# adaLN transformer block with quantized attention and ternary feed-forward weights

A Trainium2 kernel in raw Bass, and a series of changes to it. Each change is traced through the code, then its result is given.

The kernel handles `PAIRS` pairs of batch elements; the eight PSUM banks of 512 columns fix `DC` at 2, `T` at 512, `TC` at 4 and `D` at 256. Before and during the first `CUT` = 11 head slots the sync engine streams 38 weight blocks (codes and scales) and the feed-forward pieces, while the GpSimd, scalar and vector engines turn them into hi and lo tiles or ternary values, the latter kept in DRAM. The tensor engine runs projections, scores, transposes and the products with v one head per slot; the other engines do softmax and the hi/lo splits. Later slots, except the last pair's from `CUT` on, run in a `Fori` that overlaps one pair's tail with the next pair's heads. Buffers sit at hand-chosen SBUF offsets, several sharing bytes, and counting semaphores alone order the engines.

## The inputs

The reference program's inputs, by name, type and shape:

~~~text
L0_attn_x: float32 [16, 256, 256]
L0_attn_wq_codes: float32 [256, 2048]
L0_attn_wq_scales: float32 [8, 2048]
L0_attn_bq: float32 [2048]
L0_attn_wk_codes: float32 [256, 2048]
L0_attn_wk_scales: float32 [8, 2048]
L0_attn_bk: float32 [2048]
L0_attn_wv_codes: float32 [256, 2048]
L0_attn_wv_scales: float32 [8, 2048]
L0_attn_bv: float32 [2048]
L0_attn_wo_codes: float32 [2048, 256]
L0_attn_wo_scales: float32 [64, 256]
L0_attn_bo: float32 [256]
L0_ffn_W_fc: float32 [1024, 256]
L0_ffn_W_proj: float32 [256, 1024]
L0_c: float32 [16, 256]
L0_wmod: float32 [256, 1536]
~~~

## The kernel

This version passes the check below. Parts that the changes do not touch are left out, as marked.

~~~python
from contextlib import ExitStack
import numpy as np
import concourse.bass as bass
from concourse import mybir
F32 = mybir.dt.float32
F32R = mybir.dt.float32r
BF16 = mybir.dt.bfloat16
ALU = mybir.AluOpType
ACT = mybir.ActivationFunctionType
AX = mybir.AxisListType
P = 128
SA, CA1, GA, SB, CB1, GB, GABO = range(7)
NMOD = 7
def build_adaln_block(nc, x, wq_codes, wq_scales, bq, wk_codes, wk_scales, bk, wv_codes, wv_scales, bv,
                      wo_codes, wo_scales, bo, w_fc, w_proj, c, wmod, out):
    B, S, D = x.shape
    FEAT = wq_codes.shape[1]
    HD = 128
    H = FEAT // HD
    HID = w_fc.shape[0]
    BLOCK = D // wq_scales.shape[0]
    GROUP = 64
    DC = D // P
    NB = 2
    PAIRS = B // NB
    T = NB * S
    TC = T // P
    QC = S // P
    HC = HID // P
    VG = 2
    LN_EPS = 1e-5
    RMS_EPS = float(np.finfo(np.float32).eps)
    CUT = 11
    WB = 512
    NST = 4
    NSQ = 4
    NFW = 3
    TP = 2 * HID * D // P // WB
    ctx = ExitStack()
    with ctx:
        base = (int(nc.sbuf_base) + 31) // 32 * 32
        top = [base]
        def at(name, shape, dt, offset):
            return nc.alloc_sbuf_tensor_at(name, shape, dt, offset=offset)
        def room(nbytes):
            offset = top[0]
            top[0] += (nbytes + 31) // 32 * 32
            assert top[0] <= nc.sbuf_usable_end, (top[0], nc.sbuf_usable_end)
            return offset
        def own(name, shape, dt):
            return at(name, shape, dt, room(int(np.prod(shape[1:])) * (2 if dt == BF16 else 4)))
        wq = [own(f"wq_{p}", [P, DC, FEAT], F32R) for p in ("hi", "lo")]
        wk = [own(f"wk_{p}", [P, DC, FEAT], F32R) for p in ("hi", "lo")]
        wv = [own(f"wv_{p}", [P, DC, FEAT], F32R) for p in ("hi", "lo")]
        wo = [own(f"wo_{p}", [P, H, D], F32R) for p in ("hi", "lo")]
        att0 = top[0]
        v_at = top[0]
        v = [own(f"v_{p}", [P, 2, TC, VG * HD], F32R) for p in ("hi", "lo")]
        hT = [own(f"hT_{p}", [P, DC, T], F32R) for p in ("hi", "lo")]
        qT = [own(f"qT_{p}", [P, T], F32R) for p in ("hi", "lo")]
        kT = [own(f"kT_{p}", [P, T], F32R) for p in ("hi", "lo")]
        pT0 = top[0]
        pT = [[own(f"pT_{p}{s}", [P, T], F32R) for s in range(NB)] for p in ("hi", "lo")]
        prob = [own(f"prob{s}", [P, QC, S], F32) for s in range(NB)]
        oT_at = top[0]
        oT = [own(f"oT_{p}", [P, T], F32R) for p in ("hi", "lo")]
        xin_at = room(TC * D * 4)
        x_in = at("x_in", [P, TC, D], F32, xin_at)
        vecT = at("vecT", [P, DC, T], F32, xin_at)
        h4 = [at(f"h4_{b}", [P, T], F32, xin_at + b * T * 4) for b in range(2)]
        ffn0 = top[0]
        x_res = own("x_res", [P, TC, D], F32)
        h2T = [own(f"h2T_{p}", [P, DC, T], F32R) for p in ("hi", "lo")]
        sq_at = top[0]
        sq = [own(f"sq{b}", [P, T], F32) for b in range(2)]
        lnT = at("lnT", [P, DC, T], F32, sq_at)
# ... lines 77 to 79 left out
        pj_c = [own(f"pj_c{b}", [P, D], F32R) for b in range(NFW)]
        ffn_end = top[0]
        ident = own("ident", [P, P], F32)
        wait_here = own("wait_here", [P, 2], F32)
# ... lines 84 to 100 left out
        def over(name, shape, dt):
            offset = after[0]
            after[0] += (int(np.prod(shape[1:])) * (2 if dt == BF16 else 4) + 31) // 32 * 32
            assert after[0] <= ffn_end
            return at(name, shape, dt, offset)
        w_stage = [over(f"w_stage{b}", [P, WB], F32) for b in range(NST - 1)]
        s_stage = [over(f"s_stage{b}", [P, WB], F32) for b in range(NST - 1)]
        w_stage.append(at(f"w_stage{NST - 1}", [P, WB], F32, xin_at))
        s_stage.append(at(f"s_stage{NST - 1}", [P, WB], F32, xin_at + WB * 4))
        wmod_at = after[0]
        NG = WB // GROUP
        tern = [over(f"tern{b}", [P, WB], F32) for b in range(2)]
        tern_bf = over("tern_bf", [P, WB], BF16)
        tern_sg = over("tern_sg", [P, WB], F32)
        tern_q = over("tern_q", [P, WB], F32)
        tsum = over("tsum", [P, NG], F32)
        tscb = over("tscb", [P, NG], BF16)
        tsc = over("tsc", [P, NG], F32)
        tcut = over("tcut", [P, NG], F32)
        ternT = over("ternT", [P, WB], F32)
        M1 = 2 * D
        wmod1 = [at(f"wmod1_{k}", [P, M1], F32, wmod_at + k * M1 * 4) for k in range(DC)]
        wmod2 = [at(f"wmod2_{k}", [P, 6 * D - M1], F32, wmod_at + DC * M1 * 4 + k * (6 * D - M1) * 4)
                 for k in range(DC)]
        assert wmod_at + DC * 6 * D * 4 <= ffn_end
        c_t = at("c_t", [B, D], F32, pT0)
        c_e = at("c_e", [B, D], F32, pT0 + D * 4)
        c_s = at("c_s", [B, D], F32, pT0 + 2 * D * 4)
        cT = at("cT", [P, DC, B], F32, pT0 + 3 * D * 4)
        first_at = pT0 + 4 * D * 4
        W0_BYTES = VG * HD * 4
        first_at = [first_at + 2 * j * W0_BYTES for j in range(3 * DC)]
        assert first_at[-1] + 2 * W0_BYTES <= xin_at
        V_BYTES = TC * VG * HD * 4
        first_at += [v_at + (2 * part + 1) * V_BYTES + 2 * j * W0_BYTES
                     for part in range(2) for j in range(V_BYTES // (2 * W0_BYTES))]
        EARLY = len(first_at)
        w_first = [at(f"w_first{j}", [P, VG * HD], F32, first_at[j]) for j in range(EARLY)]
        s_first = [at(f"s_first{j}", [P, VG * HD], F32, first_at[j] + W0_BYTES) for j in range(EARLY)]
        def bank(name):
            return ctx.enter_context(nc.psum_tensor(name, [P, 512], F32))
        y_ps = [bank(f"y_ps{d}") for d in range(DC)]
        a_ps, b_ps = bank("a_ps"), bank("b_ps")
        s_ps = [bank(f"s_ps{s}") for s in range(NB)]
        t_ps = bank("t_ps")
        o_ps = bank("o_ps")
        fc_dram = nc.dram_tensor("fc_dram", (HC, P, DC * P), F32, kind="Internal").ap()
        pj_dram = nc.dram_tensor("pj_dram", (HC, P, D), F32, kind="Internal").ap()
        def sem(name):
            return ctx.enter_context(nc.semaphore(name))
        small_in = sem("small_in"); x0_in = sem("x0_in"); wmod1_in = sem("wmod1_in"); wmod2_in = sem("wmod2_in"); c_in = sem("c_in")
        w_first_in = [sem(f"w_first_in{j}") for j in range(EARLY)]; q_prod = sem("q_prod")
        tern_in = [sem(f"tern_in{b}") for b in range(2)]; w_in = [sem(f"w_in{b}") for b in range(NST)]
        const_set = sem("const_set"); ident_set = sem("ident_set")
        cexp = sem("cexp"); csilu = sem("csilu"); cT_ps_ready = sem("cT_ps_ready"); cT_ready = sem("cT_ready")
        mod_ps_ready = sem("mod_ps_ready"); mod2_ps_ready = sem("mod2_ps_ready"); mod_set = sem("mod_set")
        bq_set = sem("bq_set")
        t_bf = sem("t_bf"); t_dve = sem("t_dve"); t_sg = sem("t_sg"); t_abs = sem("t_abs"); t_q = sem("t_q")
        t_sc = sem("t_sc"); t_gt = sem("t_gt"); t_tr = sem("t_tr")
        t_ev = sem("t_ev"); t_out = sem("t_out")
        w_prod = sem("w_prod"); w_hi = sem("w_hi"); w_lo = sem("w_lo")
        q_ready = sem("q_ready"); k_ready = sem("k_ready"); v_ready = sem("v_ready")
        q_hi = sem("q_hi"); q_lo = sem("q_lo"); k_hi = sem("k_hi"); k_lo = sem("k_lo")
        v_hi = sem("v_hi"); v_lo = sem("v_lo")
        scores_ready = sem("scores_ready"); max_ready = sem("max_ready"); exp_done = sem("exp_done")
        inv_ready = sem("inv_ready"); norm_done = sem("norm_done")
        pT_ready = sem("pT_ready"); pT_hi = sem("pT_hi"); pT_lo = sem("pT_lo")
        o_ready = sem("o_ready"); o_hi = sem("o_hi"); o_lo = sem("o_lo")
        wo_done = sem("wo_done")
        xin_loaded = sem("xin_loaded"); xres_loaded = sem("xres_loaded")
        ln_self = [sem(f"ln_self{k}") for k in range(3)]
# ... lines 172 to 176 left out
        ln_f32 = [[sem(f"ln_f32{k}_{d}") for d in range(DC)] for k in range(2)]
        ln_lo = [sem(f"ln_lo{k}") for k in range(2)]
        modl_set = sem("modl_set"); mody_set = sem("mody_set")
        yT_act = sem("yT_act"); yT_dve = sem("yT_dve"); ytr_ready = sem("ytr_ready"); x1_done = sem("x1_done")
# ... lines 181 to 189 left out
        def wait(eng, semaphore, value):
            if isinstance(value, int) and value <= 0:
                return
            eng.wait_ge(semaphore, value)
        mats = {"q": (wq_codes, wq_scales, wq), "k": (wk_codes, wk_scales, wk), "v": (wv_codes, wv_scales, wv)}
        HB = WB // D
        W0 = VG * HD
        def blocks_of(c0, width):
            return [(m, d, c0, width) for m in "qkv" for d in range(DC)]
        def blocks_o(h0, h1):
            return [("o", 0, h, WB) for h in range(h0, h1, HB)]
        blocks = blocks_of(0, W0)
        FIRST = len(blocks)
        blocks += blocks_of(W0, W0) + blocks_o(0, 2)
        blocks += blocks_of(WB, WB) + blocks_o(2, 4)
        blocks += blocks_of(2 * WB, WB)[0:3] + blocks_o(4, 6) + blocks_of(2 * WB, WB)[3:6] + blocks_o(6, 8)
        blocks += blocks_of(3 * WB, WB)[0:3] + blocks_o(8, 10) + blocks_of(3 * WB, WB)[3:6] + blocks_o(10, 16)
        per_slot = [6, 3, 4, 3, 3, 3, 2, 2, 2, 2, 2]
        assert len(per_slot) == CUT and FIRST + sum(per_slot) == len(blocks)
        jobs = [list(range(FIRST + sum(per_slot[:h]), FIRST + sum(per_slot[:h + 1]))) for h in range(CUT)]
        dmas = [1 + HB if m == "o" else 2 for m, _, _, _ in blocks]
        def blocks_until(m, h):
            cols = HB if m == "o" else None
            return max(j for j, (mm, _, c0, width) in enumerate(blocks)
                       if mm == m and (c0 <= h < c0 + cols if cols else c0 <= h * HD < c0 + width)) + 1
        def stage(j):
            if j < EARLY:
                return w_first[j], s_first[j], w_first_in[j], 16 * dmas[j]
            b = (j - EARLY) % NST
            return w_stage[b], s_stage[b], w_in[b], 16 * sum(dmas[EARLY + b:j + 1:NST])
        def tern_source(k):
            if k < TP // 2:
                return w_fc.rearrange("(c p) n -> p c n", p=P)[:, 2 * k:2 * k + 2, :]
            k -= TP // 2
            return w_proj.rearrange("(r p) n -> p r n", p=P)[:, :, 2 * k * P:(2 * k + 2) * P]
        def weight_tile(part, m, d, c0, width):
            if m == "o":
                return wo[part][:, c0:c0 + HB, :]
            return mats[m][2][part][:, d, c0:c0 + width]
        def staged(t, m, width):
            return t[:, :].rearrange("p (h n) -> p h n", n=D) if m == "o" else t[:, 0:width]
        block = ctx.enter_context(nc.Block())
        @block.sync
        def _(sp):
            sp.dma_start(c_t[:, :], c).then_inc(c_in, 16)
            sp.dma_start(x_in[:, :, :], x_pairs[0]).then_inc(xin_loaded, 16)
            for k in range(DC):
                sp.dma_start(wmod1[k][:, :], wmod[k * P:(k + 1) * P, 0:M1]).then_inc(wmod1_in, 16)
            def load_block(j):
                m, d, c0, width = blocks[j]
                w_tile, s_tile, loaded, _ = stage(j)
                if j >= EARLY + NST:
                    sp.wait_ge(w_lo, j - NST + 1)
                elif j == EARLY + NST - 1:
                    sp.wait_ge(ln_lo[0], DC)
                if m == "o":
                    sp.dma_start(staged(w_tile, m, width),
                                 wo_codes.rearrange("(h p) n -> p h n", p=P)[:, c0:c0 + HB, :]).then_inc(loaded, 16)
                    for h in range(HB):
                        src = wo_scales.rearrange("(h g) n -> g h n", g=P // BLOCK)[:, c0 + h, :]
                        sp.dma_start(s_tile[:, h * D:(h + 1) * D], src.unsqueeze(1).to_broadcast(
                            [P // BLOCK, BLOCK, D])).then_inc(loaded, 16)
                else:
                    codes, scales, _ = mats[m]
                    sp.dma_start(w_tile[:, 0:width], codes[d * P:(d + 1) * P, c0:c0 + width]).then_inc(loaded, 16)
                    src = scales[d * (P // BLOCK):(d + 1) * (P // BLOCK), c0:c0 + width]
                    sp.dma_start(s_tile[:, 0:width], src.unsqueeze(1).to_broadcast(
                        [P // BLOCK, BLOCK, width])).then_inc(loaded, 16)
            for j in range(EARLY + NST):
                load_block(j)
                if j == FIRST - 1:
                    for t, src in ((bqs, bq), (bks, bk), (bvs, bv), (bos, bo)):
                        with nc.allow_non_contiguous_dma("biases by head"):
                            sp.dma_start(t[:, :], src.rearrange("(h p) -> p h", p=P)).then_inc(small_in, 16)
            for h in range(CUT):
                for j in jobs[h]:
                    if j >= EARLY + NST:
                        load_block(j)
                if h == 0:
                    for k in range(DC):
                        sp.dma_start(wmod2[k][:, :], wmod[k * P:(k + 1) * P, M1:]).then_inc(wmod2_in, 16)
                k = h - 1
                if 0 <= k < TP:
                    if k < 2:
                        sp.wait_ge(mod2_ps_ready, 1)
                    else:
                        sp.wait_ge(t_bf, k - 1)
                    sp.dma_start(tern[k % 2][:, :].rearrange("p (r n) -> p r n", r=2),
                                 tern_source(k)).then_inc(tern_in[k % 2], 16)
                k = h - 3
                if 0 <= k < TP:
                    sp.wait_ge(t_ev, k + 1)
                    dst, n = (fc_dram, k) if k < TP // 2 else (pj_dram, k - TP // 2)
                    sp.dma_start(dst[2 * n:2 * n + 2].rearrange("c p n -> p c n"),
                                 ternT[:, :].rearrange("p (c n) -> p c n", c=2)).then_inc(t_out, 16)
            def load_x_res(p):
                sp.dma_start(x_res[:, :, :], x_pairs[p]).then_inc(xres_loaded, 16)
            def load_x_in(p):
                sp.wait_ge(lnT_ready[0], DC * p)
                sp.dma_start(x_in[:, :, :], x_pairs[p]).then_inc(xin_loaded, 16)
            def load_ffn(p):
                def load_fc(n):
                    b = n % NFW
                    if n >= NFW:
                        sp.wait_ge(f1_ready, HC * p + n - NFW + 1)
                    sp.dma_start(fc_c[b][:, :, :].bitcast(F32).rearrange("p d n -> p (d n)"),
                                 fc_dram[n]).then_inc(fc_in[b], 16)
# ... lines 297 to 307 left out
            def store(p):
                sp.wait_ge(out_ready, 2 * (p + 1))
                sp.dma_start(out_pairs[p], x_res[:, :, :]).then_inc(out_stored, 16)
                sp.wait_ge(out_stored, 16 * (p + 1))
# ... lines 312 to 323 left out
        def _(pool):
# ... lines 325 to 327 left out
            pool.wait_ge(const_set, 3)
            pool.affine_select(out=ident[:, :], in_=ident[:, :], compare_op=ALU.not_equal, fill=1.0, base=0,
                               pattern=[[-1, P]], channel_multiplier=1).then_inc(ident_set, 1)
            def product(j):
# ... lines 332 to 336 left out
            def rstd_of(k, count):
                pool.wait_ge(var_ready[k], count)
                pool.tensor_tensor(rstd[k][:, :], veps[k][:, :], neg_half[:, :], ALU.pow).then_inc(rstd_ready[k], 1)
            def ternary(k):
                g = tern_sg[:, :].rearrange("p (g n) -> p g n", n=GROUP)
                pool.wait_ge(t_sg, k + 1)
                pool.wait_ge(t_sc, k + 1)
                pool.tensor_tensor(g, g, tsc[:, :].unsqueeze(2).to_broadcast([P, NG, GROUP]),
                                   ALU.mult).then_inc(t_q, 1)
                pool.wait_ge(t_gt, k + 1)
                pool.wait_ge(t_q, 2 * k + 1)
                pool.tensor_tensor(tern_q[:, :], tern_q[:, :], tern_sg[:, :], ALU.mult).then_inc(t_q, 1)
            rstd_of(0, 1)
            for j in range(DC, FIRST):
                product(j)
            def slot(N0, h):
                for s in range(NB):
                    pool.wait_ge(inv_ready, NB * (N0 + h) + s + 1)
                    pool.tensor_tensor(prob[s][:, :, :], prob[s][:, :, :],
                                       row_inv[:, s, :].unsqueeze(2).to_broadcast([P, QC, S]),
                                       ALU.mult).then_inc(norm_done, 1)
# ... lines 358 to 366 left out
            for h in range(CUT):
                slot(0, h)
                if 0 <= h - 2 < TP:
                    ternary(h - 2)
# ... lines 371 to 373 left out
            with pool.Fori(0, PAIRS - 1) as i:
                for h in range(CUT, H + CUT):
# ... lines 376 to 379 left out
                    if h == H + 4:
                        rstd_of(1, i + 1)
                    slot(H * i, h)
                    if h == H + 8:
                        rstd_of(2, i + 1)
            for h in range(CUT, H):
                slot(H * (PAIRS - 1), h)
            rstd_of(1, PAIRS)
            ffn(PAIRS - 1)
            rstd_of(2, PAIRS)
        @block.scalar
        def _(act):
            act.wait_ge(c_in, 16)
            act.activation(c_e[:, :], c_t[:, :], ACT.Exp, scale=-1.0).then_inc(cexp, 1)
            def split_weights(j):
                m, d, c0, width = blocks[j]
                if j < DC:
                    act.wait_ge(q_prod, j + 1)
                else:
                    act.wait_ge(w_prod, j - DC + 1)
                act.activation(weight_tile(0, m, d, c0, width), staged(stage(j)[0], m, width), ACT.Copy,
                               scale=HD ** -0.5 if m == "q" else 1.0).then_inc(w_hi, 1)
            def ternary(k):
                act.wait_ge(tern_in[k % 2], 16 * (k // 2 + 1))
                wait(act, t_q, 2 * k)
                wait(act, t_gt, k)
                act.activation(tern_bf[:, :], tern[k % 2][:, :], ACT.Copy).then_inc(t_bf, 1)
            def ternary_sign(k):
                act.wait_ge(t_bf, k + 1)
                act.activation(tern_sg[:, :], tern_bf[:, :], ACT.Sign).then_inc(t_sg, 1)
            def ternary_size(k):
                wait(act, t_tr, k)
                act.activation(tern_q[:, :], tern_bf[:, :], ACT.Abs).then_inc(t_abs, 1)
            def ln_T_f32(k, p, d, ps, tile):
                mod_tile, mod_ready, scale_row, bias_row = ((mod_ln1, modl_set, CA1, SA),
                                                            (mod_y, mody_set, CB1, SB))[k]
                act.wait_ge(lnT_ready[k], DC * p + d + 1)
                act.wait_ge(mod_ready, p + 1)
                for s in range(NB):
                    e = act.activation(tile[:, d, s * S:(s + 1) * S], ps[:, s * S:(s + 1) * S], ACT.Identity,
                                       scale=mod_tile[:, scale_row * DC + d, s:s + 1],
                                       bias=mod_tile[:, bias_row * DC + d, s:s + 1])
                e.then_inc(ln_f32[k][d], 1)
            def ln_T_hi(k, p, d, tile, dst):
                act.wait_ge(ln_f32[k][d], p + 1)
                act.activation(dst[0][:, d, :], tile[:, d, :], ACT.Copy).then_inc(ln_hi[k], 1)
            def ln1_T_hi(p):
                wait(act, v_ready, H * p)
                wait(act, k_ready, H * p)
                for d in range(DC):
                    ln_T_hi(0, p, d, lnT if type(p) is not int else vecT, hT)
            def split_q(N0, h):
                act.wait_ge(q_ready, N0 + h + 1)
                wait(act, scores_ready, NB * (N0 + h))
                act.activation(qT[0][:, :], a_ps[:, :], ACT.Identity,
                               bias=bqs[:, h % H:h % H + 1]).then_inc(q_hi, 1)
            def split_k(N0, h):
                act.wait_ge(k_ready, N0 + h + 1)
                act.activation(kT[0][:, :], b_ps[:, :], ACT.Identity,
                               bias=bks[:, h % H:h % H + 1]).then_inc(k_hi, 1)
            def split_v(N0, m):
                act.wait_ge(v_ready, N0 + m + 1)
                wait(act, o_ready, NB * (N0 + m // 2 * 2 - 3) + m % 2 + 1)
                act.activation(v[0][:, (m // 2) % 2, (m % 2) * QC:(m % 2 + 1) * QC, :],
                               a_ps[:, :].rearrange("p (t n) -> p t n", t=QC), ACT.Copy).then_inc(v_hi, 1)
            def split_o(N0, h):
                act.wait_ge(o_ready, NB * (N0 + h) + 2)
                wait(act, wo_done, N0 + h)
                act.activation(oT[0][:, :], o_ps[:, :], ACT.Identity,
                               bias=bvs[:, h % H:h % H + 1]).then_inc(o_hi, 1)
            def split_p(N0, h, s):
                act.wait_ge(pT_ready, NB * (N0 + h) + s + 1)
                wait(act, o_ready, NB * (N0 + h - 1) + s + 1)
                act.activation(pT[0][s][:, :], t_ps[:, :], ACT.Copy).then_inc(pT_hi, 1)
            def softmax_exp(N0, h, s):
# ... lines 455 to 459 left out
                e.then_inc(exp_done, 1)
            def slot(N0, h, fill=True, first=None, second=None, gap=None):
                if fill:
                    split_v(N0, h)
                if h >= 2:
                    split_o(N0, h - 2)
                if first:
                    first()
                if gap:
                    gap(0)
                if h >= 1:
                    split_p(N0, h - 1, 0)
                if gap:
                    gap(1)
                if fill:
                    softmax_exp(N0, h, 0)
                if gap:
                    gap(2)
                if second:
                    second()
                if h >= 1:
                    split_p(N0, h - 1, 1)
                if fill:
                    softmax_exp(N0, h, 1)
            def after_y(p, ln1_count):
                act.wait_ge(wo_done, H * (p + 1))
                act.wait_ge(mody_set, p + 1)
                act.wait_ge(ln_lo[0], DC * ln1_count)
                for s in range(NB):
                    act.activation(vecT[:, 0, s * S:(s + 1) * S], y_ps[0][:, s * S:(s + 1) * S], ACT.Identity,
                                   scale=mod_y[:, GA * DC, s:s + 1],
                                   bias=mod_y[:, GABO * DC, s:s + 1]).then_inc(yT_act, 1)
            def ffn(p, projected):
                def relu(n):
# ... lines 494 to 499 left out
                    act.activation(sq[n % NSQ][:, :], s_ps[n % 2][:, :], ACT.Relu).then_inc(relu_done, 1)
                act.wait_ge(ln_lo[1], DC * (p + 1))
                def hi(n):
                    act.wait_ge(sq_done, HC * p + n + 1)
# ... lines 504 to 570 left out
        def _(dve):
            dve.wait_ge(cexp, 1)
            dve.tensor_scalar(c_e[:, :], c_e[:, :], 1.0, None, ALU.add).then_inc(csilu, 1)
            dve.wait_ge(csilu, 1)
            dve.reciprocal(c_s[:, :], c_e[:, :]).then_inc(csilu, 1)
# ... lines 576 to 579 left out
            def ln_stats(k, p, tile, ts):
                for t in ts:
                    dve.bn_stats(stats[k][:, t, :], tile[:, t, :]).then_inc(ln_self[k], 1)
            def ln_var(k, p):
# ... lines 584 to 587 left out
                dve.wait_ge(ln_self[k], (2 * TC) * (p + 1))
                dve.tensor_scalar(veps[k][:, :], mv[k][:, :, 1], LN_EPS, None, ALU.add).then_inc(var_ready[k], 1)
            def ln_apply(k, p, tile, dst, ts):
                dve.wait_ge(rstd_ready[k], p + 1)
# ... lines 592 to 595 left out
            HALVES = (range(0, TC // 2), range(TC // 2, TC))
# ... lines 597 to 611 left out
            def copy_mod(dst, p):
                return dve.tensor_copy(dst[:, :, :], mod[:, p, :, :])
# ... lines 614 to 625 left out
            def second_modulation():
# ... lines 627 to 636 left out
                for k in (GB, GA):
# ... lines 638 to 640 left out
                    dve.wait_ge(mod_set, n_set + 1)
                    dve.tensor_scalar(sign, sign, -1.0, None, ALU.add).then_inc(mod_set, 1)
                    dve.wait_ge(mod_set, n_set + 2)
                    dve.tensor_tensor(g, g, sign, ALU.mult).then_inc(mod_set, 1)
# ... lines 645 to 655 left out
            def ternary_scale(k):
                dve.wait_ge(t_bf, k + 1)
                dve.tensor_reduce(tsum[:, :], tern_bf[:, :].rearrange("p (g n) -> p g n", n=GROUP), AX.X, ALU.add,
                                  apply_absolute_value=True).then_inc(t_dve, 1)
                dve.wait_ge(t_dve, 3 * k + 1)
                dve.tensor_scalar(tscb[:, :], tsum[:, :], 1.0 / GROUP, None, ALU.mult).then_inc(t_dve, 1)
                dve.wait_ge(t_dve, 3 * k + 2)
                wait(dve, t_q, 2 * k)
                dve.tensor_scalar(tsc[:, :], tscb[:, :], float(np.float32(1.0011717677116394e-08)), None,
                                  ALU.max).then_inc(t_sc, 1)
                dve.wait_ge(t_sc, k + 1)
                dve.tensor_scalar(tcut[:, :], tsc[:, :], 257.0 / 512.0, None, ALU.mult).then_inc(t_dve, 1)
            def ternary_cut(k):
                dve.wait_ge(t_dve, 3 * k + 3)
# ... lines 670 to 673 left out
            def ternary_out(k):
                dve.wait_ge(t_tr, k + 1)
                wait(dve, t_out, 16 * k)
                dve.tensor_copy(ternT[:, :], b_ps[:, :]).then_inc(t_ev, 1)
# ... lines 678 to 687 left out
            def ln_T_lo(k, p, d, tile, dst):
                dve.wait_ge(ln_hi[k], DC * p + d + 1)
                dve.tensor_tensor(dst[1][:, d, :], tile[:, d, :], dst[0][:, d, :].bitcast(F32),
                                  ALU.subtract).then_inc(ln_lo[k], 1)
            def split_q(N0, h):
                dve.wait_ge(q_hi, N0 + h + 1)
                dve.scalar_tensor_tensor(qT[1][:, :], a_ps[:, :], bqs[:, h % H:h % H + 1], qT[0][:, :].bitcast(F32),
                                         ALU.add, ALU.subtract).then_inc(q_lo, 1)
            def split_k(N0, h):
                dve.wait_ge(k_hi, N0 + h + 1)
                dve.scalar_tensor_tensor(kT[1][:, :], b_ps[:, :], bks[:, h % H:h % H + 1], kT[0][:, :].bitcast(F32),
                                         ALU.add, ALU.subtract).then_inc(k_lo, 1)
            def split_v(N0, m):
                dve.wait_ge(v_hi, N0 + m + 1)
                half = slice((m % 2) * QC, (m % 2 + 1) * QC)
                dve.tensor_tensor(v[1][:, (m // 2) % 2, half, :], a_ps[:, :].rearrange("p (t n) -> p t n", t=QC),
                                  v[0][:, (m // 2) % 2, half, :].bitcast(F32), ALU.subtract).then_inc(v_lo, 1)
            def split_o(N0, h):
                dve.wait_ge(o_hi, N0 + h + 1)
                dve.scalar_tensor_tensor(oT[1][:, :], o_ps[:, :], bvs[:, h % H:h % H + 1], oT[0][:, :].bitcast(F32),
                                         ALU.add, ALU.subtract).then_inc(o_lo, 1)
            def split_p(N0, h, s):
                dve.wait_ge(pT_hi, NB * (N0 + h) + s + 1)
                dve.tensor_tensor(pT[1][s][:, :], t_ps[:, :], pT[0][s][:, :].bitcast(F32),
                                  ALU.subtract).then_inc(pT_lo, 1)
            def row_max(N0, h, s):
                dve.wait_ge(scores_ready, NB * (N0 + h) + s + 1)
                wait(dve, exp_done, NB * (N0 + h - 1) + s + 1)
                dve.tensor_reduce(neg_max[:, s, :], s_ps[s][:, :].rearrange("p (q k) -> p q k", q=QC), AX.X,
                                  ALU.max, negate=True).then_inc(max_ready, 1)
            def row_inverse(N0, h, s):
                dve.wait_ge(exp_done, NB * (N0 + h) + s + 1)
                wait(dve, norm_done, NB * (N0 + h - 1) + s + 1)
                dve.reciprocal(row_inv[:, s, :], row_sum[:, s, :]).then_inc(inv_ready, 1)
            def slot(N0, h, fill=True, proj=True, first=None, second=None, third=None, fourth=None, job=()):
                if fill:
                    split_v(N0, h)
                if first:
                    if h >= 2:
                        split_o(N0, h - 2)
                    first()
                if fill:
                    row_max(N0, h, 0)
                if h >= 2 and not first:
                    split_o(N0, h - 2)
                if h >= 1:
                    split_p(N0, h - 1, 0)
                if second:
                    second()
                if fill:
                    row_max(N0, h, 1)
                if third:
                    third()
                if fill:
                    row_inverse(N0, h, 0)
                if h >= 1:
                    split_p(N0, h - 1, 1)
                if fill:
                    row_inverse(N0, h, 1)
                if fourth:
                    fourth()
                if proj:
                    split_q(N0, h + 1)
                for j in job[0:1]:
                    split_weights(j)
                if proj:
                    split_k(N0, h + 1)
                for j in job[1:]:
                    split_weights(j)
            def after_y(p, ln1_count):
                dve.wait_ge(wo_done, H * (p + 1))
                dve.wait_ge(ln_lo[0], DC * ln1_count)
                dve.wait_ge(mody_set, p + 1)
                for s in range(NB):
# ... lines 762 to 764 left out
            def residual(p, half, ps):
                dve.wait_ge(ytr_ready, 2 * p + half + 1)
                dve.wait_ge(xres_loaded, 16 * (p + 1))
                xr = x_res[:, 2 * half:2 * half + 2, :].rearrange("p t d -> p (t d)")
                dve.tensor_tensor(xr, ps[:, :], xr, ALU.add).then_inc(x1_done, 1)
            def set_mod_y(p):
                copy_mod(mod_y, p).then_inc(mody_set, 1)
            def ffn(p):
                def square(n):
                    dve.wait_ge(relu_done, HC * p + n + 1)
                    dve.scalar_tensor_tensor(sq[n % NSQ][:, :], s_ps[n % 2][:, :], 0.0, sq[n % NSQ][:, :],
                                             ALU.max, ALU.mult).then_inc(sq_done, 1)
# ... lines 777 to 787 left out
                for s in range(NB):
                    dve.tensor_scalar(lnT[:, 1, s * S:(s + 1) * S], b_ps[:, s * S:(s + 1) * S],
                                      mod_y[:, GB * DC + 1, s:s + 1], None, ALU.mult).then_inc(zT_dve, 1)
            def mean_square(p):
                dve.wait_ge(ms_ready, p + 1)
                dve.tensor_scalar(veps[2][:, :], o_ps[:, 0:2 * TC:2], 1.0 / HID, RMS_EPS,
                                  ALU.mult, ALU.add).then_inc(var_ready[2], 1)
# ... lines 795 to 809 left out
            dve.wait_ge(small_in, 64)
            dve.tensor_scalar(bqs[:, :], bqs[:, :], HD ** -0.5, None, ALU.mult).then_inc(bq_set, 1)
            dve.wait_ge(bq_set, 1)
            split_q(0, 0)
            split_k(0, 0)
            for h in range(CUT):
                pieces = [h - n if 0 <= h - n < TP else None for n in (2, 3)]
                def second():
                    if h == 1:
                        second_modulation()
                    if pieces[0] is not None:
                        ternary_scale(pieces[0])
                def third():
                    if pieces[1] is not None:
                        ternary_out(pieces[1])
                def fourth():
                    if pieces[0] is not None:
                        ternary_cut(pieces[0])
                slot(0, h, second=second, third=third, fourth=fourth, job=jobs[h])
            with dve.Fori(0, PAIRS - 1) as i:
                for h in range(CUT, H + CUT):
                    slot(H * i, h, first=(lambda: ffn(i)) if h == H + 8 else None,
# ... lines 832 to 836 left out
                         third={H + 5: lambda: ln_T_lo(1, i, 0, lnT, h2T),
                                H + 6: lambda: ln_T_lo(1, i, 1, lnT, h2T)}.get(h),
                         fourth={11: lambda: (dve.wait_ge(xin_loaded, 16 * (i + 2)),
                                              ln_stats(0, i + 1, x_in, HALVES[0])),
                                 12: lambda: ln_apply(0, i + 1, x_in, x_in, HALVES[0]),
# ... lines 842 to 882 left out
        def _(pe):
            PARTS = ((0, 0), (0, 1), (1, 0))
# ... lines 885 to 904 left out
            def ternary(h, k):
                pe.wait_ge(k_lo, h + 1)
                pe.wait_ge(t_q, 2 * k + 2)
                for c2 in range(2):
                    for d in range(DC):
                        col = c2 * D + d * P if k < TP // 2 else d * 2 * P + c2 * P
                        mm = pe.transpose(b_ps[:, (c2 * DC + d) * P:(c2 * DC + d + 1) * P],
                                          tern_q[:, col:col + P], ident[:, :])
                mm.then_inc(t_tr, 1)
            def ln_transpose(k, p, d, ps):
                pe.wait_ge(xn_ready[k], TC * (p + 1))
                for t in range(TC):
                    mm = pe.transpose(ps[:, t * P:(t + 1) * P], x_in[:, t, d * P:(d + 1) * P], ident[:, :])
                mm.then_inc(lnT_ready[k], 1)
# ... lines 919 to 933 left out
            def q_proj(N0, h):
                wait(pe, v_lo, N0 + h)
                project(a_ps, wq, N0, h).then_inc(q_ready, 1)
            def k_proj(N0, h):
                wait(pe, k_lo, N0 + h)
                project(b_ps, wk, N0, h).then_inc(k_ready, 1)
# ... lines 940 to 982 left out
            def out_proj(N0, h, p):
# ... lines 984 to 991 left out
                mm.then_inc(wo_done, 1)
            def slot(N0, h, p, fill=True, proj=True, early=None, late=None, free_b=None, free_o=None,
                     hT_changes=None, done=False, prepared=True):
                def weights(m, head):
                    if not prepared:
                        pe.wait_ge(w_lo, blocks_until(m, head))
                if not done:
                    if fill:
                        scores(N0, h, 0)
                    if h >= 1:
                        transpose_p(N0, h - 1, 0)
                if fill:
                    scores(N0, h, 1)
                if early:
                    early()
                if proj and not hT_changes:
                    weights("q", h + 1)
                    q_proj(N0, h + 1)
                if h >= 1:
                    transpose_p(N0, h - 1, 1)
                if late:
                    late()
                if h >= 2 and not done:
                    weights("o", h - 2)
                    out_proj(N0, h - 2, p)
                if hT_changes:
                    p_times_v(N0, h - 1, 0)
                    hT_changes()
                    q_proj(N0, h + 1)
                    k_proj(N0, h + 1)
                    p_times_v(N0, h - 1, 1)
                    v_proj(N0, h + 1)
                    return
                if free_b:
                    free_b()
                if proj:
                    weights("k", h + 1)
                    k_proj(N0, h + 1)
                if free_o:
                    free_o()
                if h >= 1:
                    p_times_v(N0, h - 1, 0)
                if proj:
                    weights("v", h + 1)
                    v_proj(N0, h + 1)
                if h >= 1:
                    p_times_v(N0, h - 1, 1)
            def ffn(p, N0=None, h=None):
                def loads(b):
                    return len(range(b, HC, NFW))
                def first(n):
                    pe.wait_ge(fc_in[n % NFW], 16 * (loads(n % NFW) * p + n // NFW + 1))
                    if n >= 2:
                        pe.wait_ge(sq_done, HC * p + n - 1)
                    for d in range(DC):
                        for b in range(2):
                            mm = pe.matmul(s_ps[n % 2][:, :], fc_c[n % NFW][:, d, :], h2T[b][:, d, :],
                                           start=d == 0 and b == 0, stop=d == DC - 1 and b == 1)
                    mm.then_inc(f1_ready, 1)
                def second(n):
                    pe.wait_ge(pj_in[n % NFW], 16 * (loads(n % NFW) * p + n // NFW + 1))
                    pe.wait_ge(r_lo, HC * p + n + 1)
                    for d in range(DC):
                        for b in range(2):
                            mm = pe.matmul((a_ps, b_ps)[d][:, :], pj_c[n % NFW][:, d * P:(d + 1) * P],
                                           pT[b][n % 2][:, :], start=n == 0 and b == 0,
                                           stop=n == HC - 1 and b == 1)
                    mm.then_inc(f2_done, 1)
                pe.wait_ge(ln_lo[1], DC * (p + 1))
                first(0)
                first(1)
# ... lines 1063 to 1083 left out
            def y_back(p, half, ps):
                pe.wait_ge(yT_act, NB * p + half + 1)
                pe.wait_ge(yT_dve, NB * p + half + 1)
                back_transpose(half, ps, vecT, ytr_ready)
            def z_back(p, half, ps):
                pe.wait_ge(zT_act, NB * p + half + 1)
                pe.wait_ge(zT_dve, NB * p + half + 1)
                back_transpose(half, ps, lnT, ztr_ready)
            ln_transpose(0, 0, 0, a_ps)
            ln_transpose(0, 0, 1, b_ps)
            pe.wait_ge(ln_lo[0], DC)
            pe.wait_ge(w_lo, DC)
            q_proj(0, 0)
# ... lines 1097 to 1100 left out
            for h in range(CUT):
                k = h - 3
                if h == 1:
                    slot(0, h, 0, early=second_modulation, free_b=lambda: pe.wait_ge(mod_set, 2), prepared=False)
                elif 0 <= k < TP:
                    slot(0, h, 0, late=lambda: ternary(h, k), free_b=lambda: pe.wait_ge(t_ev, k + 1),
                         prepared=False)
                else:
                    slot(0, h, 0, prepared=False)
            pe.wait_ge(w_lo, len(blocks))
            with pe.Fori(0, PAIRS - 1) as i:
                for h in range(CUT, H + CUT):
# ... lines 1113 to 1126 left out
                        def early():
                            pe.wait_ge(k_lo, N0 + h + 1)
                            work()
# ... lines 1130 to 1132 left out
                    slot(N0, h, i if h < H + 2 else i + 1, early=early, free_b=free_b, done=h == H + 8,
                         late=(lambda: square_sum(i)) if h == H + 8 else None,
                         free_o=(lambda: pe.wait_ge(var_ready[2], i + 1)) if h == H + 8 else None,
                         hT_changes=(lambda: pe.wait_ge(ln_lo[0], DC * (i + 2))) if h == H - 1 else None)
            p = PAIRS - 1
            N0 = H * p
# ... lines 1139 to 1154 left out
_INS = ["L0_attn_x", "L0_attn_wq_codes", "L0_attn_wq_scales", "L0_attn_bq", "L0_attn_wk_codes",
        "L0_attn_wk_scales", "L0_attn_bk", "L0_attn_wv_codes", "L0_attn_wv_scales", "L0_attn_bv",
        "L0_attn_wo_codes", "L0_attn_wo_scales", "L0_attn_bo", "L0_ffn_W_fc", "L0_ffn_W_proj", "L0_c", "L0_wmod"]
def kernel(**inputs):
# ... lines 1159 to 1164 left out
    for name in _INS:
        a = _np.ascontiguousarray(inputs[name])
        arrays[f"in_{name}"] = a
        args.append(nc.dram_tensor(f"in_{name}", a.shape, _mybir.dt.from_np(a.dtype), kind="ExternalInput").ap())
    shape = inputs["L0_attn_x"].shape
    args.append(nc.dram_tensor("out_dram", shape, _mybir.dt.float32, kind="ExternalOutput").ap())
# ... lines 1171 to 1174 left out
~~~

## The check

Each version is built for the chip and then run in the instruction-level simulator with its race detector on. The run must end, and the outputs must be finite and agree with the reference within bounds. A version can fail by a data race (a PSUM bank conflict among them), a semaphore race, a deadlock, NaN or inf, wrong values, a read of memory that it has not written, or a refusal by the build. The simulator fills memory that was never written with NaN and refuses most reads of bytes that still belong to an earlier tile.

## Change 1, to the kernel above

~~~diff
--- before.py
+++ after.py
@@ -32,7 +32,7 @@
     RMS_EPS = float(np.finfo(np.float32).eps)
     CUT = 11
     WB = 512
-    NST = 4
+    NST = 3
     NSQ = 4
     NFW = 3
     TP = 2 * HID * D // P // WB
~~~

The change cuts the later weight staging buffers from four to three, so every count and offset derived from `NST` follows. Two things are to be checked: whether no `w_lo` wait in `load_block` depends on work that needs a transfer queued behind it on `sp`, and whether the `ln_lo[0]` wait still guards the first load into the `w_stage`/`s_stage` pair at `xin_at`.

`EARLY` is 6 + 4 = 10, so blocks 0 to 12 load ahead of the `h` loop; `jobs[1]` is blocks 12 to 14 and `jobs[2]` blocks 15 to 18. Block j >= 13 waits for `w_lo` at j - 2, the split of block j - 3, the last user of its pair. Only block 18 waits on its own round: block 15, first job of the vector engine's slot 2. All other `w_lo` waits in `load_block` reach earlier slots. Vector slot s takes `tern` piece s - 2 and, through `t_out`, waits for the stores up to piece s - 4, both queued in round s - 1. The tensor slot's `weights` waits count only blocks from earlier slots, 13 in slot 2. Nothing that a `w_lo` wait needs is queued behind it.

`w_stage2` lies at `xin_at` and `s_stage2` 2048 bytes further, together the 4096 bytes of `x_in` and `vecT`. `stage(12)` gives b = (12 - 10) % 3 = 2, and 12 equals `EARLY + NST - 1`, so that load takes the `elif`. `ln_T_lo` counts `ln_lo[0]` after reading each half of the tile made from the transposed `x_in`; at 2 both halves are read and the bytes are free.

Verdict: it passes the check.

Result: the version passed the check.

## Change 2, to the kernel above

~~~diff
--- before.py
+++ after.py
@@ -150,7 +150,7 @@
             return ctx.enter_context(nc.semaphore(name))
         small_in = sem("small_in"); x0_in = sem("x0_in"); wmod1_in = sem("wmod1_in"); wmod2_in = sem("wmod2_in"); c_in = sem("c_in")
         w_first_in = [sem(f"w_first_in{j}") for j in range(EARLY)]; q_prod = sem("q_prod")
-        tern_in = [sem(f"tern_in{b}") for b in range(2)]; w_in = [sem(f"w_in{b}") for b in range(NST)]
+        tern_in = sem("tern_in"); w_in = [sem(f"w_in{b}") for b in range(NST)]
         const_set = sem("const_set"); ident_set = sem("ident_set")
         cexp = sem("cexp"); csilu = sem("csilu"); cT_ps_ready = sem("cT_ps_ready"); cT_ready = sem("cT_ready")
         mod_ps_ready = sem("mod_ps_ready"); mod2_ps_ready = sem("mod2_ps_ready"); mod_set = sem("mod_set")
@@ -275,7 +275,7 @@
                     else:
                         sp.wait_ge(t_bf, k - 1)
                     sp.dma_start(tern[k % 2][:, :].rearrange("p (r n) -> p r n", r=2),
-                                 tern_source(k)).then_inc(tern_in[k % 2], 16)
+                                 tern_source(k)).then_inc(tern_in, 16)
                 k = h - 3
                 if 0 <= k < TP:
                     sp.wait_ge(t_ev, k + 1)
@@ -400,7 +400,7 @@
                 act.activation(weight_tile(0, m, d, c0, width), staged(stage(j)[0], m, width), ACT.Copy,
                                scale=HD ** -0.5 if m == "q" else 1.0).then_inc(w_hi, 1)
             def ternary(k):
-                act.wait_ge(tern_in[k % 2], 16 * (k // 2 + 1))
+                act.wait_ge(tern_in, 16 * (k + 1))
                 wait(act, t_q, 2 * k)
                 wait(act, t_gt, k)
                 act.activation(tern_bf[:, :], tern[k % 2][:, :], ACT.Copy).then_inc(t_bf, 1)
~~~

The change replaces the two `tern_in` semaphores, one per `tern` buffer, with a single one that counts all pieces. Two things are to be checked: whether `tern_in` reaching `16 * (k + 1)` proves that all of piece `k` has landed in `tern[k % 2]`, and whether the `mod2_ps_ready` and `t_bf` waits on `sp` keep piece `k + 1` from incrementing `tern_in` before that wait has passed.

Each `tern` load covers 128 partitions and adds 16 to `tern_in`; the scalar engine's `ternary(k)` waits for 16 * (k + 1) and then copies `tern[k % 2]`. The DMA page of the Trainium skill states that the 16 comes as single increments from engines finishing independently, and that two loads in flight on one semaphore can fill each other's count. So 16 proves piece 0 only if piece 1 cannot add before all of piece 0 has landed.

Pieces 0 and 1 are queued in rounds 1 and 2, both behind `sp.wait_ge(mod2_ps_ready, 1)`, which one event satisfies. Between them stand the loads of blocks 15 to 18, waiting for `w_lo` at 12 to 15; these count splits up to block 14, a job of vector slot 1, while `ternary_scale(0)`, with its wait on `t_bf`, runs in slot 2. From k = 2 on, `t_bf` at k - 1 proves the copy of piece k - 2, one piece short.

Piece 1 can therefore raise `tern_in` towards 32 while the wait for 16 still stands, and on a chip `tern[0]` can be copied with parts not landed.

Verdict: it fails with a semaphore race.

Result: the version failed with a semaphore race.

~~~text
SemaphoreRace: SP (I-223) increments semaphore 116:tern_in from 16 to 32 and is not ordered after Activation (I-979)'s wait for it >= 16, which can be met by SP (I-209) (incremented it to 16) and also by this update: on hardware the wait may pass after either.
~~~

## Change 3, to the kernel above

~~~diff
--- before.py
+++ after.py
@@ -240,8 +240,6 @@
                 w_tile, s_tile, loaded, _ = stage(j)
                 if j >= EARLY + NST:
                     sp.wait_ge(w_lo, j - NST + 1)
-                elif j == EARLY + NST - 1:
-                    sp.wait_ge(ln_lo[0], DC)
                 if m == "o":
                     sp.dma_start(staged(w_tile, m, width),
                                  wo_codes.rearrange("(h p) n -> p h n", p=P)[:, c0:c0 + HB, :]).then_inc(loaded, 16)
~~~

The change removes the wait on `ln_lo[0]` before the load of block `EARLY + NST - 1`, the first into the last staging pair. Two things are to be checked: whether the bytes of `x_in` and `vecT` at `xin_at` are past their last use when that load writes `w_stage3` and `s_stage3`, and whether another wait ahead of it on `sp` implies that `ln_lo[0]` has reached `DC`.

With `EARLY` 10 and `NST` 4, block 13 is the first user of index 3. `w_stage3` takes 2048 bytes at `xin_at` and `s_stage3` the next 2048, which is `x_in[:, 0:2, :]` and `x_in[:, 2:4, :]`, and all of `vecT`. `x_in` is read by the tensor engine's `ln_transpose(0, 0, d, ...)` once `xn_ready[0]` reaches 4; `vecT` is read later by `ln_T_lo`, which counts `ln_lo[0]`. The bytes are free when that count is 2.

On `sp` the queue runs `c_t`, `x_in`, two `wmod1` loads, then `load_block(0)` to `load_block(13)` with the four bias loads after block 5. The test `j >= EARLY + NST` is false for all fourteen, so none of them waits. The first wait on `sp` is block 14's, for `w_lo` at 11, behind block 13 in the queue.

No semaphore leads from the transposes of `x_in` to block 13's write of `w_stage3`. The codes can land in `x_in` before or while the tensor engine reads the normalised rows there, and on a chip `hT` could be made from weight codes.

Verdict: it fails with a data race.

Result: the version failed with a data race.

~~~text
RaceCondition: Single-core race (core 0)
WRITE(w_stage3_122) without proper synchronization with prior op READ(x_in_73) which is PE instruction #11, but this WRITE is only synchronized with PE instructions through #0. The current op is SDMA packets on HWDGE queue of SP (qSPDynamicHW) engines 0,1,2,3,4,5,6,7,8,9,10,11,12,13,14,15 (#35 on engine 0).
Prior Instruction I-3689 :  PE Matmult wait:S[xn_ready0]>=4 out=[dt.float32@a_ps_set:[[512, 128], [1, 128]]] in=[dt.float32@ident_92_set:[[128, 128], [1, 128]], dt.float32@x_in_73_set:[[1024, 128], [1, 128]]] start_tensor_calc=True stop_tensor_calc=True is_transpose=True tile_size=(128, 128) tile_position=(0, 0) 
[cut]
~~~
